# A change to a kernel

A Trainium2 kernel in raw Bass. Each change is traced through the code before it is run; then its result is given, and at the end why.

## The inputs

From the reference program:

~~~python
kernel_name = 'mk_gps_d1_gnn_r8_2ac593'
~~~

The reference program's inputs, by name, type and shape:

~~~text
x: float32 [1250, 512]
src: int32 [21250]
dst: int32 [21250]
L0_gnn_W1: float32 [512, 512]
L0_gnn_b1: float32 [512]
L0_gnn_W2: float32 [512, 512]
L0_gnn_b2: float32 [512]
L0_mix_Wq: float32 [512, 512]
L0_mix_Wkv: float32 [1024, 512]
L0_ffn_ln_scale: float32 [512]
L0_ffn_ln_bias: float32 [512]
L0_ffn_shared_in_w: float32 [2048, 512]
L0_ffn_shared_out_w: float32 [512, 1024]
L0_ffn_shared_out_b: float32 [512]
L0_ffn_expert_in_w: float32 [2048, 512]
L0_ffn_expert_out_weight: float32 [8, 512, 1024]
L0_ffn_expert_out_bias: float32 [8, 512]
L0_ffn_group_gate_w: float32 [2, 512]
L0_ffn_expert_gate_w: float32 [8, 512]
L0_ffn_group_bias: float32 [2]
L0_ffn_expert_bias: float32 [8]
~~~

## The kernel

This version passes the check below. Parts that the changes do not touch are left out, as marked.

~~~python
from contextlib import ExitStack
import numpy as np
import concourse.bass as bass
from concourse import mybir
F32 = mybir.dt.float32
F16 = mybir.dt.float16
I32 = mybir.dt.int32
U32 = mybir.dt.uint32
ALU = mybir.AluOpType
ACT = mybir.ActivationFunctionType
AX = mybir.AxisListType
N_NODES, D, HEADS, HID = 1250, 512, 8, 1024
N_EDGES = 21250
P = 125
T = N_NODES // P
KB = D // 128
HB = HID // 128
EXPERTS, GROUPS, PER_GROUP = 8, 2, 4
GATES = GROUPS + EXPERTS
CHUNKS = N_EDGES // P
HALF = CHUNKS // 2
RING = 4
COLS = [(0, 417), (417, 417), (834, 416)]
# ... lines 24 to 26 left out
JW = 32
U_WK, U_WV, U_WQ, U_W1, U_W2, U_EIN, U_SIN, U_SOUT, U_EXP = 0, 1, 2, 3, 4, 5, 9, 13, 15
N_UNITS = U_EXP + 2 * EXPERTS
LATE = 8
U_LATE = N_UNITS - LATE
SLOT_WK, SLOT_WV, SLOT_WQ, SLOT_W1, SLOT_W2 = 4, 5, 6, 14, 15
SLOT_EIN, SLOT_SIN, SLOT_SOUT, SLOT_LATE = 0, 4, 11, 16 - LATE
S_X = 2.0 ** 8
S_F = 2.0 ** 6
S_W = 2.0 ** 8
S_G = 2.0 ** -4
S_H = 2.0 ** 4
# ... lines 39 to 44 left out
        self.nc, self.at, self.end = nc, start, start + size
    def put(self, name, shape, dt):
        size = int(np.prod(shape[1:])) * (2 if dt == F16 else 4)
        t = self.nc.alloc_sbuf_tensor_at(name, list(shape), dt, offset=self.at, align_bytes=4)
        self.at += (size + 3) // 4 * 4
        assert self.at <= self.end, (name, self.at, self.end)
        return t
def gps_layer(nc, d, out, hid_dram):
    with ExitStack() as ctx:
        base = (nc.sbuf_base + 31) // 32 * 32
# ... lines 55 to 57 left out
        def slots(first, n=1):
            return region(base + first * slot_bytes, n * slot_bytes)
# ... lines 60 to 62 left out
        r_f = region(r_stage.end, T * D * 4)
        r_g = region(r_f.end, 20000)
        small = region(r_g.end, nc.sbuf_usable_end - r_g.end)
# ... lines 66 to 68 left out
        def again(r):
            return region(r.end - size_of[r], size_of[r])
        size_of = {r_f: T * D * 4, r_g: 20000}
        xn = r_f.put("xn", [P, 2, T, D], F16)
        xnT = r_g.put("xnT", [128, 2, KB, N_NODES], F16)
# ... lines 74 to 76 left out
        a_row = r.put("a_row", [P, WIDE + 1], F16)
        band = r.put("band", [P, N_NODES - P + WIDE + 1], F16)
        z1 = r.put("z1", [P, 2, D], F32)
# ... lines 80 to 85 stand in the diff
        dstf = r.put("dstf", [P, CHUNKS + 2], F32)
        dst2 = r.put("dst2", [HALF, 2, P], I32)
# ... lines 88 to 102 left out
        vbuf = r.put("vbuf", [P, 2, D], F32)
# ... lines 104 to 109 left out
        r1T = slots(8, 3).put("r1T", [128, 2, KB, N_NODES], F16)
        ebuf = region(*spare).put("ebuf", [128, 2, D], F32)
# ... lines 112 to 124 stand in the diff
        mask16 = r.put("mask16", [P, T, EXPERTS], F16)
        before = r.put("before", [P, T + 1, EXPERTS], F16)
        oh8 = r.put("oh8", [P, 2, T, EXPERTS], F32)
        tk = r.put("tk", [P, 8, 2 * T], F32)
# ... lines 129 to 141 stand in the diff
        h32_s = r.put("h32_s", [128, 2, 417], F32)
        acc = slots(13).put("acc", [P, 2, D], F32)
        hsh = slots(8, 3).put("hsh", [128, HB, N_NODES], F16)
# ... lines 145 to 149 left out
        heT = again(r_g).put("heT", [128, 2, 2, HB, 128], F16)
        ident = small.put("ident", [128, 128], F16)
# ... lines 152 to 160 stand in the diff
        tabs = small.put("tabs", [1, 32], I32)
        tabf = small.put("tabf", [1, 32], F32)
# ... lines 163 to 168 left out
        node_id = small.put("node_id", [P, T], F32)
        tlo = small.put("tlo", [T, 2], F32)
        pad_row = small.put("pad_row", [128, 1], F32)
        bias9 = small.put("bias9", [EXPERTS + 1, 2, D], F16)
        eidt = small.put("eidt", [1, JW], I32)
        gidx = small.put("gidx", [128, JW], U32)
        sidx = small.put("sidx", [128, JW], U32)
        wsl = small.put("wsl", [128, JW], F32)
        gcur = small.put("gcur", [128, 2], U32)
        scur = small.put("scur", [128, 2], U32)
        ps = ctx.enter_context(nc.psum_tensor("ps", [128, 8, 512], F32))
# ... lines 180 to 183 left out
        b2_in, hid_out, acc_out, pad_out = sem("b2_in"), sem("hid_out"), sem("acc_out"), sem("pad_out")
        const_ok, const2_ok = sem("const_ok"), sem("const2_ok")
        w_scaled = sem("w_scaled")
        w_hi, w_lo = sem("w_hi"), sem("w_lo")
# ... lines 188 to 193 left out
        a_copied, a_turned, adj_out = sem("a_copied"), sem("a_turned"), sem("adj_out")
# ... lines 195 to 197 left out
        xn_hi, xn_lo = sem("xn_hi"), sem("xn_lo")
        xcol_ps, xcol_out = sem("xcol_ps"), sem("xcol_out")
        k_ps, v_ps, k_act, k_done, v_done, kv_used = (
            sem("k_ps"), sem("v_ps"), sem("k_act"), sem("k_done"), sem("v_done"), sem("kv_used"))
# ... lines 202 to 207 left out
        w2_ps, x1_done, zt_ps, ft_act, f_hi, f_lo, gate_ps, lg_done = (
            sem("w2_ps"), sem("x1_done"), sem("zt_ps"), sem("ft_act"), sem("f_hi"), sem("f_lo"),
            sem("gate_ps"), sem("lg_done"))
        ei_ps, ei_sil, ei_mul, ei_hi, ei_lo = (
            sem("ei_ps"), sem("ei_sil"), sem("ei_mul"), sem("ei_hi"), sem("ei_lo"))
        rank_in, rank_ps, hots_ok, slot_ps, slots_ok, cnt_ps, cnt_ok, eid_ok = (
            sem("rank_in"), sem("rank_ps"), sem("hots_ok"), sem("slot_ps"), sem("slots_ok"),
            sem("cnt_ps"), sem("cnt_ok"), sem("eid_ok"))
        si_ps, si_sil, si_mul, si_hi, si_lo = (
            sem("si_ps"), sem("si_sil"), sem("si_mul"), sem("si_hi"), sem("si_lo"))
# ... lines 218 to 222 left out
        sel_ok, sel_exp, identf_ok = sem("sel_ok"), sem("sel_exp"), sem("identf_ok")
# ... lines 224 to 226 left out
        def tiles(eng, step, peeled=1):
            for i in range(peeled):
                step(i)
            with eng.Fori(peeled, T // 2) as i:
                step(i)
        first_units = [(U_WK, SLOT_WK), (U_WV, SLOT_WV), (U_WQ, SLOT_WQ), (U_W1, SLOT_W1), (U_W2, SLOT_W2)]
        def later(i, b, n=1):
            return not isinstance(i, int) or 2 * i + b >= n
# ... lines 235 to 259 left out
        def _(pool):
# ... lines 261 to 292 left out
            def nodes(i, last=False):
                for b in range(2):
                    t = 2 * i + b
                    if not (last and b == 1):
                        node_low(t + 1, 1 - b)
                    pool.wait_ge(k_act, t + 1)
                    pool.sem_inc(passed, 1)
                    pool.tensor_tensor(kbuf[:, b, :], ekey[:, b, :], kbuf[:, b, :], ALU.add).then_inc(k_done, 1)
                    pool.wait_ge(k_done, t + 1)
                    pool.sem_inc(passed, 1)
                    pool.tensor_tensor(ksum[:, :], ksum[:, :], kbuf[:, b, :], ALU.add).then_inc(ksum_c, 1)
                    if isinstance(i, int) and i < 2 and t >= 1:
                        low_part(*first_units[t + 1])
# ... lines 306 to 314 left out
            def add_att(i):
                for b in range(2):
                    t = 2 * i + b
                    pool.tensor_tensor(x_sb[:, t, :], x_sb[:, t, :], b2b[:, :], ALU.add).then_inc(att_added, 1)
# ... lines 319 to 324 left out
            def ein_low(i):
                for b in range(2):
                    for j in range(2):
                        n = 2 * (2 * i + b) + j
                        pool.wait_ge(ei_hi, n + 1)
# ... lines 330 to 336 stand in the diff
                    for c, (at, w) in enumerate(COLS):
                        n = 3 * m2 + c
# ... lines 339 to 345 stand in the diff
            pool.memset(pad0[:, :], 0.0).then_inc(pad_ok, 1)
            pool.wait_ge(hid_out, 16 * T)
            pool.wait_ge(slots_ok, 1)
            def fetch(i, b):
                j = 2 * i + b
                pool.tensor_copy(gcur[:, b:b + 1], gidx[:, bass.ds(j, 1)]).then_inc(idx_ok, 1)
                pool.wait_ge(idx_ok, j + 1)
                pool.sem_inc(passed, 1)
                pool.indirect_dma_start(
                    out=got[:, b, :], out_offset=None, in_=hid_dram[:, :],
                    in_offset=bass.IndirectOffsetOnAxis(ap=gcur[:, b:b + 1], axis=0)).then_inc(got_ok[b], 16)
            def put(i, b):
                j = 2 * i + b
                pool.tensor_copy(scur[:, b:b + 1], sidx[:, bass.ds(j, 1)]).then_inc(idx2_ok, 1)
                pool.wait_ge(idx2_ok, j + 1)
                pool.wait_ge(y_ok, j + 1)
                if later(i, b):
                    pool.wait_ge(added, 16 * j)
                pool.sem_inc(passed, 1)
                pool.indirect_dma_start(
                    out=out[:, :], out_offset=bass.IndirectOffsetOnAxis(ap=scur[:, b:b + 1], axis=0),
                    in_=y[:, b, :], in_offset=None, compute_op=ALU.add).then_inc(added, 16)
# ... lines 368 to 385 left out
        def _(act):
            def split_hi(u, slot, half=None):
                half = u % 2 if half is None else half
                act.wait_ge(stage_in, 16 * (u + 1))
                act.activation(wslots[:, slot, 0, :], stage[:, half, :], ACT.Copy, scale=S_W).then_inc(w_hi, 1)
# ... lines 391 to 399 left out
            act.activation(bias9[:, 0, :], bias_in[:, :], ACT.Copy, scale=S_W).then_inc(bias_hi, 1)
            act.activation(b1s[:, :], b1[:, :], ACT.Copy, scale=S_G).then_inc(par_ok, 1)
            act.activation(lns[:, :, :], lnp[:, :, :], ACT.Copy, scale=S_F).then_inc(par_ok, 1)
# ... lines 403 to 405 left out
            def normal(t, b, reused):
                if reused:
                    act.wait_ge(xn_lo, t - 1)
                act.activation(z1[:, b, :], x_sb[:, t, :], ACT.Identity, scale=r1[:, 6, bass.ds(t, 1)],
# ... lines 410 to 415 stand in the diff
                    if not (last and b == 1):
                        normal(t + 1, 1 - b, later(i, b))
                    end = act.value_load(tabs[0:1, bass.ds(t + 1, 1)], min_val=1, max_val=T * (HALF + 1))
                    act.wait_ge(hot_used, end + RING)
                    if later(i, b):
# ... lines 421 to 430 stand in the diff
                        act.wait_ge(kv_used, t - 1)
                    act.activation(ekey[:, b, :], ps[0:P, 3, :], ACT.Relu,
                                   scale=-1 / (S_X * S_W)).then_inc(k_neg, 1)
# ... lines 434 to 451 stand in the diff
                nodes(i)
            nodes(T // 2 - 1, last=True)
            def queries(i):
                for m2 in range(2):
                    for c, (at, w) in enumerate(COLS):
                        n = 3 * m2 + c
                        bank = [0, 1, 2, 3, 6, 7][n]
# ... lines 459 to 461 left out
                        act.activation(ebuf[:, n % 2, 0:w], ps[:, bank, 0:w], ACT.Relu,
                                       scale=-1 / (S_X * S_W)).then_inc(q_neg, 1)
                        act.activation(qT[:, 2 * i + m2, at:at + w], ps[:, bank, 0:w], ACT.Relu,
                                       scale=1 / (S_X * S_W))
# ... lines 466 to 540 left out
            act.wait_ge(hid_out, 16 * (T - 2))
            store_hidden(T - 2, 0)
# ... lines 543 to 579 stand in the diff
                    t = 2 * i + b
                    act.wait_ge(so_done, t + 1)
                    act.dma_start(out[bass.ds(t * P, P), :], acc[:, b, :]).then_inc(acc_out, 16)
# ... lines 583 to 588 stand in the diff
                if later(i, b, 2):
                    act.wait_ge(ex_ps, j - 1)
                act.activation(heT[:, b, 0, :, :], ps16[:, 4 + 2 * b, :].rearrange("p (h n) -> p h n", h=HB),
                               ACT.Copy).then_inc(ht_hi, 1)
            def weighted(i, b):
# ... lines 594 to 597 left out
                act.activation(y[:, b, :], ps[:, b, :], ACT.Copy, scale=wsl[:, bass.ds(j, 1)]).then_inc(y_ok, 1)
# ... lines 599 to 612 left out
        def _(dve):
            steps = [0]
            def link(ins):
                steps[0] += 1
                ins.then_inc(dve_c, 1)
                dve.wait_ge(dve_c, steps[0])
            def split_lo(u, slot, half=None):
                half = u % 2 if half is None else half
                dve.wait_ge(w_hi, u + 1)
                dve.scalar_tensor_tensor(out=wslots[:, slot, 1, :], in0=stage[:, half, :], scalar=S_W,
                                         in1=wslots[:, slot, 0, :], op0=ALU.mult, op1=ALU.subtract)\
                   .then_inc(w_lo, 1)
# ... lines 625 to 789 left out
            def norm2(i):
                for b in range(2):
# ... lines 792 to 806 left out
                    dve.tensor_tensor(fT[:, 1, :, bass.ds(t * P, P)], ft[:, b, :, :],
                                      fT[:, 0, :, bass.ds(t * P, P)], ALU.subtract).then_inc(f_lo, 1)
                    if isinstance(i, int) and i == 0:
                        split_lo(U_SOUT + b, SLOT_SOUT + b)
            tiles(dve, norm2, peeled=2)
# ... lines 812 to 821 stand in the diff
                return ap.broadcast_to((P, T, n))
            pg = PER_GROUP
# ... lines 824 to 940 stand in the diff
                for b in range(2):
                    t = 2 * i + b
# ... lines 943 to 945 left out
                    dve.scalar_tensor_tensor(out=acc[:, b, :], in0=ps[0:P, 6 + b, :], scalar=1 / (S_H * S_W),
                                             in1=x_sb[:, t, :], op0=ALU.mult, op1=ALU.add).then_inc(so_done, 1)
# ... lines 948 to 967 left out
        def _(pe):
            def product(out_ap, left, right, blocks, start=True, stop=True):
                for k in range(blocks):
                    for lh, rh in ((0, 0), (0, 1), (1, 0)):
                        ins = pe.matmul(out_ap, left(lh, k), right(rh, k), start=start and k + lh + rh == 0,
                                        stop=stop and k == blocks - 1 and lh == 1)
                return ins
            def weight(slot, h, k, at=0, n=512):
                return wslots[:, slot, h, k * 512 + at:k * 512 + at + n] if isinstance(at, int) else \
                    wslots[:, slot, h, bass.ds(at + k * 512, n)]
# ... lines 978 to 985 left out
            def state(t, b, first):
                pe.wait_ge(k_done, t + 1)
                pe.wait_ge(v_done, t + 1)
                for a in range(KB):
                    ins = pe.matmul(ps[:, 5, a * 128:(a + 1) * 128], kbuf[:, b, a * 128:(a + 1) * 128],
# ... lines 991 to 997 stand in the diff
                        pe.wait_ge(a_copied, t)
                    for c in range(3):
                        at = N_NODES - P + c * 417
                        pe.matmul(ps[0:P, c, 0:417], ident[0:P, 0:P], band[:, bass.ds(at - t * P, 417)],
                                  start=True, stop=True)
                    first = pe.value_load(tabs[0:1, bass.ds(t, 1)], min_val=0, max_val=T * (HALF + 1))
                    end = pe.value_load(tabs[0:1, bass.ds(t + 1, 1)], min_val=1, max_val=T * (HALF + 1))
                    with pe.Fori(first, end) as v:
                        pe.wait_ge(hot_ready, v + 1)
                        for q in range(2):
                            place = (v % RING) * 2 + q
                            for c in range(3):
                                ins = pe.matmul(ps[0:P, c, 0:417], hot_dst[:, place, 0:P],
# ... lines 1011 to 1042 stand in the diff
                ins = pe.matmul(ps[:, 4, 2 * a:2 * a + 2], ksum[:, a * 128:(a + 1) * 128], onesf[0:P, :],
                                start=True, stop=True)
            ins.then_inc(ksum_ps, 1)
            pe.wait_ge(adj_out, T)
            pe.wait_ge(k_act, T)
            pe.wait_ge(v_done, T)
            pe.wait_ge(w_lo, U_WQ + 1)
# ... lines 1050 to 1117 left out
            def norm2(i):
                for b in range(2):
# ... lines 1120 to 1122 left out
                    product(ps[0:P, 4 + b, :], lambda h, k: r1T[:, h, k, bass.ds(t * P, P)],
                            lambda h, k: weight(SLOT_W2, h, k), KB).then_inc(w2_ps, 1)
                    if later(i, b):
                        gates(t - 1, 1 - b, later(i, b, 2))
                        ein(t - 1, later(i, b, 2))
                    turn2(t, b, later(i, b))
# ... lines 1129 to 1147 stand in the diff
                        if not first or n >= 3:
                            pe.wait_ge(si_mul, 6 * u + n - 2)
                        for half in range(2):
                            ins = product(
                                ps[:, 2 * c + half, 0:w],
                                lambda h, k: wslots[:, SLOT_SIN + u, h,
# ... lines 1154 to 1162 stand in the diff
                ins = pe.matmul(ps[0:EXPERTS, [6, 7, 0][t // 4], (t % 4) * P:(t % 4 + 1) * P], mask16[:, t, :],
                                ident[0:P, 0:P], start=True, stop=True)
            ins.then_inc(cnt_ps, 1)
            pe.wait_ge(cnt_ok, 3)
            pe.wait_ge(si_lo, 24)
            pe.wait_ge(w_lo, U_SOUT + 2)
# ... lines 1169 to 1256 left out
~~~

## The check

Each version is built for the chip and then run in the instruction-level simulator with its race detector on. The run must end, and the outputs must be finite and agree with the reference within bounds. A version can fail by a data race, a semaphore race, a deadlock, NaN or inf, wrong values, a read of memory that it has not written, or a refusal by the build. The simulator fills memory that was never written with NaN and refuses most reads of bytes that still belong to an earlier tile.

## Change 1, to the kernel above

~~~diff
--- before.py
+++ after.py
@@ -80,6 +80,8 @@
         ekey = r.put("ekey", [P, 2, D], F32)
         ksum = r.put("ksum", [P, D], F32)
         bias_in = r.put("bias_in", [EXPERTS + 1, D], F32)
+        b1 = r.put("b1", [128, KB], F32)
+        lnp = r.put("lnp", [128, 2, KB], F32)
         srci = r.put("srci", [P, CHUNKS], I32)
         dsti = r.put("dsti", [P, CHUNKS], I32)
         srcf = r.put("srcf", [P, CHUNKS + 2], F32)
@@ -112,13 +114,12 @@
         att = region(*spare).put("att", [P, 2, D], F32)
         rbuf = region(*spare).put("rbuf", [128, 2, 417], F32)
         adjT = region(r_q.end - 424, 3 * slot_bytes + 424).put("adjT", [P, T, N_NODES], F16)
-        fT = again(r_f).put("fT", [128, 2, KB, N_NODES], F16)
+        r = again(r_f)
+        fT = r.put("fT", [128, 2, KB, N_NODES], F16)
+        lg = r.put("lg", [P, T, GATES], F32)
         r = again(r_g)
         z2 = r.put("z2", [P, 2, D], F32)
         ft = r.put("ft", [128, 2, KB, P], F32)
-        hot_p = r.put("hot_p", [P, 2 * T, 128], F16)
-        hot_j = r.put("hot_j", [P, 2 * T, 4, JW], F16)
-        lg = r.put("lg", [P, T, GATES], F32)
         identf = r.put("identf", [128, 128], F32)
         r = region(*spare)
         cntT = r.put("cntT", [EXPERTS + 1, N_NODES], F16)
@@ -129,13 +130,15 @@
         r = slots(14)
         sil = r.put("sil", [P, 2, D], F32)
         h32 = r.put("h32", [P, 2, D], F32)
-        r = slots(8, 2)
+        r = slots(14, 2)
         rt = r.put("rt", [P, 12, T, EXPERTS], F32)
         iop = r.put("iop", [128, 128], F32)
         thr = r.put("thr", [P, JW + 1], F32)
         ge16 = r.put("ge16", [P, 2 * T, JW + 1], F16)
         c16 = r.put("c16", [P, 2 * T], F16)
         padw = r.put("padw", [128, JW], F32)
+        hot_p = r.put("hot_p", [P, 2 * T, 128], F16)
+        hot_j = r.put("hot_j", [P, 2 * T, 4, JW], F16)
         he = slots(13).put("he", [P, 2, 2, HID], F16)
         r = slots(13)
         sil_s = r.put("sil_s", [128, 2, 417], F32)
@@ -152,9 +155,7 @@
         tri = small.put("tri", [128, 128], F16)
         ones = small.put("ones", [128, 128], F16)
         onesf = small.put("onesf", [128, 2], F32)
-        b1 = small.put("b1", [128, KB], F32)
         b1s = small.put("b1s", [128, KB], F32)
-        lnp = small.put("lnp", [128, 2, KB], F32)
         lns = small.put("lns", [128, 2, KB], F32)
         gw = small.put("gw", [128, KB, GATES], F32)
         gb = small.put("gb", [P, GATES], F32)
@@ -330,7 +331,7 @@
                         pool.tensor_tensor(he[:, b, 1, j * 512:(j + 1) * 512], h32[:, j, :],
                                            he[:, b, 0, j * 512:(j + 1) * 512], ALU.subtract).then_inc(ei_lo, 1)
             tiles(pool, ein_low)
-            pool.wait_ge(w2_ps, T)
+            pool.wait_ge(ei_lo, 2 * T)
             pool.iota(iop[:, :], [[1, 128]], base=0, channel_multiplier=0, **exact).then_inc(const2_ok, 1)
             def sin_low(u):
                 for m2 in range(2):
@@ -339,7 +340,6 @@
                         pool.wait_ge(si_hi, 6 * u + n + 1)
                         pool.tensor_tensor(hsl[:, 2 * u + m2, at:at + w], h32_s[:, n % 2, 0:w],
                                            hsh[:, 2 * u + m2, at:at + w], ALU.subtract).then_inc(si_lo, 1)
-            pool.wait_ge(slots_ok, 1)
             with pool.Fori(0, 4) as u:
                 sin_low(u)
             pool.wait_ge(si_ps, 24)
@@ -410,6 +410,11 @@
                                bias=r1[:, 7, bass.ds(t, 1)]).then_inc(z1_ok, 1)
                 act.wait_ge(z1_ok, t + 1)
                 act.activation(xn[:, 0, t, :], z1[:, b, :], ACT.Copy).then_inc(xn_hi, 1)
+            def node_columns(t):
+                act.wait_ge(xcol_ps, t + 1)
+                act.activation(xnT[:, :, :, bass.ds(t * P, P)],
+                               ps[:, 6:8, 0:4 * P].rearrange("p a (k n) -> p a k n", k=KB),
+                               ACT.Copy).then_inc(xcol_out, 1)
             def nodes(i, last=False):
                 for b in range(2):
                     t = 2 * i + b
@@ -421,10 +426,6 @@
                         act.wait_ge(a_turned, t)
                     act.activation(a_row[:, 0:WIDE].rearrange("p (c w) -> p c w", c=3),
                                    ps[0:P, 0:3, 0:417], ACT.Copy).then_inc(a_copied, 1)
-                    act.wait_ge(xcol_ps, t + 1)
-                    act.activation(xnT[:, :, :, bass.ds(t * P, P)],
-                                   ps[:, 6:8, 0:4 * P].rearrange("p a (k n) -> p a k n", k=KB),
-                                   ACT.Copy).then_inc(xcol_out, 1)
                     act.wait_ge(k_ps, t + 1)
                     if later(i, b, 2):
                         act.wait_ge(ksum_c, t - 1)
@@ -434,18 +435,21 @@
                     act.activation(kbuf[:, b, :], ps[0:P, 3, :], ACT.Relu, scale=1 / (S_X * S_W))
                     act.wait_ge(k_neg, t + 1)
                     act.activation(ekey[:, b, :], ekey[:, b, :], ACT.Exp, scale=-1.0).then_inc(k_act, 1)
-                    act.wait_ge(v_ps, t + 1)
-                    act.activation(vbuf[:, b, :], ps[0:P, 4, :], ACT.Copy,
-                                   scale=1 / (S_X * S_W * N_NODES)).then_inc(v_done, 1)
                     act.wait_ge(a_turned, t + 1)
                     v = ps16[0:P, 6:8, 0:640].rearrange("p a (s c) -> p a s c", c=128)[:, :, :, 0:P]
                     o = adjT[:, :, bass.ds(t * P, P)].rearrange("p (a s) c -> p a s c", a=2)
                     act.activation(o, v, ACT.Copy).then_inc(adj_out, 1)
+                    act.wait_ge(v_ps, t + 1)
+                    act.activation(vbuf[:, b, :], ps[0:P, 4, :], ACT.Copy,
+                                   scale=1 / (S_X * S_W * N_NODES)).then_inc(v_done, 1)
+                    if not (last and b == 1):
+                        node_columns(t + 1)
                     if isinstance(i, int) and i < 2 and t >= 1:
                         scale_and_split_hi(*first_units[t + 1])
             scale_and_split_hi(*first_units[0])
             normal(0, 0, False)
             scale_and_split_hi(*first_units[1])
+            node_columns(0)
             nodes(0)
             nodes(1)
             with act.Fori(2, T // 2 - 1) as i:
@@ -543,37 +547,43 @@
             ein_high(T - 1, 1, 0)
             ein_silu(T - 1, 1, 1, True)
             ein_high(T - 1, 1, 1)
-            for u in range(2):
-                split_hi(U_EXP + u, u)
             store_hidden(T - 1, 1)
+            act.wait_ge(hid_out, 16 * T)
+            def expert_units(u, n):
+                for q in range(n):
+                    split_hi(2 * u + (U_EXP + q), 2 * u + q, (U_EXP + q) % 2)
+            def sin(u, m2, c):
+                at, w = COLS[c]
+                n = 3 * m2 + c
+                act.wait_ge(si_ps, 6 * u + n + 1)
+                if not isinstance(u, int) or u or n >= 2:
+                    act.wait_ge(si_mul, 6 * u + n - 1)
+                act.activation(sil_s[:, n % 2, 0:w], ps[:, 2 * c, 0:w], ACT.Silu,
+                               scale=1 / (S_F * S_W)).then_inc(si_sil, 1)
+                act.wait_ge(si_mul, 6 * u + n + 1)
+                act.activation(hsh[:, 2 * u + m2, at:at + w], h32_s[:, n % 2, 0:w], ACT.Copy).then_inc(si_hi, 1)
+            sin(0, 0, 0)
             act.wait_ge(sel_ok, 1)
             act.activation(rt[:, 2, :, 0:PER_GROUP], rt[:, 1, :, 0:PER_GROUP], ACT.Exp).then_inc(sel_exp, 1)
-            act.wait_ge(hid_out, 16 * T)
-            act.wait_ge(slots_ok, 1)
-            act.wait_ge(eid_ok, 1)
-            def sin(u, first):
-                split_hi(U_EXP + 2 + u, 2 + u)
-                for m2 in range(2):
-                    for c, (at, w) in enumerate(COLS):
-                        n = 3 * m2 + c
-                        act.wait_ge(si_ps, 6 * u + n + 1)
-                        if not first or n >= 2:
-                            act.wait_ge(si_mul, 6 * u + n - 1)
-                        act.activation(sil_s[:, n % 2, 0:w], ps[:, 2 * c, 0:w], ACT.Silu,
-                                       scale=1 / (S_F * S_W)).then_inc(si_sil, 1)
-                        act.wait_ge(si_mul, 6 * u + n + 1)
-                        act.activation(hsh[:, 2 * u + m2, at:at + w], h32_s[:, n % 2, 0:w], ACT.Copy)\
-                            .then_inc(si_hi, 1)
-            sin(0, True)
-            with act.Fori(1, 4) as u:
-                sin(u, False)
+            sin(0, 0, 1)
+            sin(0, 0, 2)
+            expert_units(0, 2)
+            for c in range(3):
+                sin(0, 1, c)
+            with act.Fori(1, 3) as u:
+                expert_units(u, 2)
+                for n in range(6):
+                    sin(u, n // 3, n % 3)
+            expert_units(3, 1)
+            for n in range(6):
+                sin(3, n // 3, n % 3)
             act.wait_ge(cnt_ps, 1)
             for g, n in ((0, 4), (1, 4), (2, 2)):
                 act.activation(cntT[0:EXPERTS, g * 500:g * 500 + n * P], ps[0:EXPERTS, [6, 7, 0][g], 0:n * P],
                                ACT.Copy, scale=S_H).then_inc(cnt_ok, 1)
             act.wait_ge(pad_ok, 1)
             act.dma_start(out[N_NODES:N_NODES + 128, :], pad0[:, :]).then_inc(pad_out, 16)
-            for u in range(6, 2 * EXPERTS - LATE):
+            for u in range(7, 2 * EXPERTS - LATE):
                 split_hi(U_EXP + u, u)
             def sout(i):
                 for b in range(2):
@@ -583,6 +593,7 @@
             with act.Fori(0, T // 2) as i:
                 sout(i)
             act.wait_ge(acc_out, 16 * T)
+            act.wait_ge(slots_ok, 1)
             def turned_hi(i, b):
                 j = 2 * i + b
                 act.wait_ge(tr_ps, j + 1)
@@ -812,10 +823,6 @@
             logits(T - 1)
             for j in range(2):
                 ein_product(T - 1, 1, j, True)
-            for u in range(2):
-                split_lo(U_EXP + u, u)
-            dve.wait_ge(const2_ok, 1)
-            dve.wait_ge(lg_done, T)
             def plane(k, n=EXPERTS):
                 return rt[:, k, :, 0:n]
             def wide(ap, n):
@@ -824,117 +831,153 @@
             in1st, in2nd, best = rt[:, 0, :, 0:1], rt[:, 0, :, 1:2], rt[:, 0, :, 2:3]
             second, total, inv = rt[:, 0, :, 3:4], rt[:, 0, :, 4:5], rt[:, 0, :, 5:6]
             c1, c2 = rt[:, 0, :, 6:7], rt[:, 0, :, 7:8]
-            link(dve.tensor_tensor(in2nd, lg[:, :, 1:2], lg[:, :, 0:1], ALU.is_gt))
-            link(dve.tensor_scalar(in1st, in2nd, -1.0, 1.0, ALU.mult, ALU.add))
-            link(dve.tensor_tensor(plane(3, pg), lg[:, :, 2:2 + pg], wide(in1st, pg), ALU.mult))
-            link(dve.tensor_tensor(plane(4, pg), lg[:, :, 2 + pg:2 + 2 * pg], wide(in2nd, pg), ALU.mult))
-            link(dve.tensor_tensor(plane(3, pg), plane(3, pg), plane(4, pg), ALU.add))
-            link(dve.tensor_reduce(best, plane(3, pg), AX.X, ALU.max))
-            dve.tensor_tensor(plane(1, pg), plane(3, pg), wide(best, pg), ALU.subtract).then_inc(sel_ok, 1)
-            link(dve.tensor_scalar(rt[:, 5, 0, 0:pg], iop[0:P, 0:pg], -1.0, float(pg), ALU.mult, ALU.add))
             rank4 = rt[:, 5, 0:1, 0:pg].broadcast_to((P, T, pg))
-            dve.wait_ge(sel_exp, 1)
-            link(dve.tensor_reduce(total, plane(2, pg), AX.X, ALU.add))
-            link(dve.reciprocal(inv, total))
-            link(dve.tensor_tensor(plane(2, pg), plane(2, pg), wide(inv, pg), ALU.mult))
+            slot_f, j_f, p_f, lo_f = tk[:, 0, :], tk[:, 1, :], tk[:, 2, :], tk[:, 3, :]
             def choose(probs, value, hot):
                 link(dve.tensor_reduce(value, probs, AX.X, ALU.max))
                 link(dve.tensor_tensor(hot, probs, wide(value, pg), ALU.is_equal))
                 link(dve.tensor_tensor(hot, hot, rank4, ALU.mult))
                 link(dve.tensor_reduce(total, hot, AX.X, ALU.max))
                 link(dve.tensor_tensor(hot, hot, wide(total, pg), ALU.is_equal))
-            choose(plane(2, pg), best, plane(3, pg))
-            link(dve.scalar_tensor_tensor(out=plane(6, pg), in0=plane(3, pg), scalar=-2.0, in1=plane(2, pg),
-                                          op0=ALU.mult, op1=ALU.add))
-            choose(plane(6, pg), second, plane(4, pg))
-            link(dve.tensor_tensor(total, best, second, ALU.add))
-            link(dve.tensor_scalar(total, total, 1e-8, None, ALU.add))
-            link(dve.reciprocal(inv, total))
-            link(dve.tensor_tensor(c1, best, inv, ALU.mult))
-            link(dve.tensor_tensor(c2, second, inv, ALU.mult))
-            for k in range(2):
-                dve.tensor_tensor(oh8[:, k, :, 0:pg], plane(3 + k, pg), wide(in1st, pg), ALU.mult)
-                link(dve.tensor_tensor(oh8[:, k, :, pg:], plane(3 + k, pg), wide(in2nd, pg), ALU.mult))
-            link(dve.tensor_tensor(mask16[:, :, :], oh8[:, 0, :, :], oh8[:, 1, :, :], ALU.add))
-            link(dve.memset(before[:, 0, :], 0.0))
-            for t in range(T):
-                link(dve.tensor_tensor(before[:, t + 1, :], before[:, t, :], mask16[:, t, :], ALU.add))
-            dve.nop().then_inc(rank_in, 1)
-            dve.memset(cntT[:, :], S_H)
-            link(dve.tensor_scalar(thr[:, :], iop[0:P, 0:JW + 1], 128.0, None, ALU.mult))
-            dve.nop().then_inc(const2_ok, 1)
-            dve.wait_ge(rank_ps, 1)
-            taken = rt[:, 7, :, :].rearrange("p t e -> p (t e)").rearrange("p (e k) -> p e k", e=EXPERTS)
-            link(dve.tensor_tensor(
-                taken, ps[0:P, 6, 128:136].rearrange("p (e k) -> p e k", k=1).broadcast_to((P, EXPERTS, T)),
-                thr[:, 0:T].rearrange("p (e k) -> p e k", e=1).broadcast_to((P, EXPERTS, T)), ALU.is_gt))
-            n_e, incl, start_e, ones8 = rt[:, 8, 0, :], rt[:, 8, 1, :], rt[:, 8, 2, :], rt[:, 8, 3, :]
-            link(dve.tensor_reduce(n_e, taken, AX.X, ALU.add))
-            link(dve.tensor_scalar(n_e, n_e, 1.0, None, ALU.max))
-            link(dve.memset(ones8, 1.0))
-            link(dve.tensor_tensor_scan(incl, ones8, n_e, 0.0, ALU.mult, ALU.add))
-            link(dve.tensor_tensor(start_e, incl, n_e, ALU.subtract))
-            eids = rt[0:1, 10:12, :, :].rearrange("p a t e -> p (a t e)")
-            hits = ge16[0:1, 0:8, :].rearrange("p a b -> p (a b)")[:, 0:JW * (EXPERTS - 1)]\
-                .rearrange("p (j e) -> p j e", j=JW)
-            link(dve.tensor_tensor(
-                hits, rt[0:1, 8, 2:3, 1:EXPERTS].broadcast_to((1, JW, EXPERTS - 1)),
-                iop[0:1, 0:JW].rearrange("p (j e) -> p j e", e=1).broadcast_to((1, JW, EXPERTS - 1)), ALU.is_le))
-            link(dve.tensor_reduce(eids[:, 0:JW], hits, AX.X, ALU.add))
-            dve.tensor_copy(eidt[:, :], eids[:, 0:JW]).then_inc(eid_ok, 1)
-            link(dve.tensor_scalar(rt[:, 8, 4, :], start_e, 128.0, None, ALU.mult))
-            link(dve.tensor_tensor(plane(6), ps[0:P, 6, 0:T * EXPERTS].rearrange("p (t e) -> p t e", t=T),
-                                   rt[:, 8, 4:5, :].broadcast_to((P, T, EXPERTS)), ALU.add))
-            slot_f, j_f, p_f, lo_f = tk[:, 0, :], tk[:, 1, :], tk[:, 2, :], tk[:, 3, :]
-            for k in range(2):
-                link(dve.tensor_tensor(plane(7), oh8[:, k, :, :], plane(6), ALU.mult))
-                link(dve.tensor_reduce(slot_f[:, k * T:(k + 1) * T], plane(7), AX.X, ALU.add))
-            link(dve.tensor_tensor(ge16[:, :, :],
-                                   slot_f.rearrange("p (n j) -> p n j", j=1).broadcast_to((P, 2 * T, JW + 1)),
-                                   thr[:, :].rearrange("p (n j) -> p n j", n=1).broadcast_to((P, 2 * T, JW + 1)),
-                                   ALU.is_ge))
-            link(dve.tensor_reduce(j_f, ge16[:, :, 1:], AX.X, ALU.add))
-            link(dve.scalar_tensor_tensor(out=p_f, in0=j_f, scalar=-128.0, in1=slot_f, op0=ALU.mult, op1=ALU.add))
-            dve.tensor_tensor(hot_p[:, :, :],
-                              iop[0:P, :].rearrange("p (n j) -> p n j", n=1).broadcast_to((P, 2 * T, 128)),
-                              p_f.rearrange("p (n j) -> p n j", j=1).broadcast_to((P, 2 * T, 128)), ALU.is_equal)
-            link(dve.tensor_tensor(hot_j[:, :, 3, :], ge16[:, :, 0:JW], ge16[:, :, 1:], ALU.subtract))
-            link(dve.tensor_copy(tk[:, 4, 0:T].rearrange("p (t o) -> p t o", o=1), c1))
-            link(dve.tensor_copy(tk[:, 4, T:2 * T].rearrange("p (t o) -> p t o", o=1), c2))
-            link(dve.tensor_copy(c16[:, :], tk[:, 4, :]))
-            link(dve.tensor_tensor(lo_f, tk[:, 4, :], c16[:, :], ALU.subtract))
-            def spread(ap):
-                return ap.rearrange("p (n j) -> p n j", j=1).broadcast_to((P, 2 * T, JW))
-            for k in range(2):
-                half = slice(k * T, (k + 1) * T)
-                dve.tensor_tensor(hot_j[:, half, 0, :], hot_j[:, half, 3, :],
-                                  node_id[:, :].rearrange("p (n j) -> p n j", j=1).broadcast_to((P, T, JW)), ALU.mult)
-            dve.tensor_tensor(hot_j[:, :, 1, :], hot_j[:, :, 3, :], spread(c16[:, :]), ALU.mult)
-            dve.tensor_tensor(hot_j[:, :, 2, :], hot_j[:, :, 3, :], spread(lo_f), ALU.mult).then_inc(hots_ok, 1)
-            dve.wait_ge(slot_ps, 1)
-            node_s, whi_s, wlo_s, full_s = (ps[:, 7, JW * k:JW * (k + 1)] for k in range(4))
-            dve.tensor_copy(gidx[:, :], node_s)
-            link(dve.tensor_scalar(wsl[:, :], wlo_s, 1 / (S_H * S_W), None, ALU.mult))
-            link(dve.scalar_tensor_tensor(out=wsl[:, :], in0=whi_s, scalar=1 / (S_H * S_W), in1=wsl[:, :],
-                                          op0=ALU.mult, op1=ALU.add))
-            link(dve.tensor_scalar(padw[:, 0:JW], full_s, -1.0, 1.0, ALU.mult, ALU.add))
-            dve.scalar_tensor_tensor(out=sidx[:, :], in0=padw[:, 0:JW], scalar=pad_row[:, :], in1=node_s,
-                                     op0=ALU.mult, op1=ALU.add).then_inc(slots_ok, 1)
-            def sin(u, first):
-                split_lo(U_EXP + 2 + u, 2 + u)
-                for m2 in range(2):
-                    for c, (at, w) in enumerate(COLS):
-                        n = 3 * m2 + c
-                        dve.wait_ge(si_sil, 6 * u + n + 1)
-                        if not first or n >= 2:
-                            dve.wait_ge(si_lo, 6 * u + n - 1)
-                        dve.scalar_tensor_tensor(out=h32_s[:, n % 2, 0:w], in0=ps[:, 2 * c + 1, 0:w],
-                                                 scalar=S_H / (S_F * S_W), in1=sil_s[:, n % 2, 0:w],
-                                                 op0=ALU.mult, op1=ALU.mult).then_inc(si_mul, 1)
-            sin(0, True)
-            with dve.Fori(1, 4) as u:
-                sin(u, False)
-            for u in range(6, 2 * EXPERTS - LATE):
+            def choose_group():
+                dve.wait_ge(const2_ok, 1)
+                dve.wait_ge(lg_done, T)
+                dve.wait_ge(ei_mul, 2 * T)
+                dve.wait_ge(w2_ps, T)
+                link(dve.tensor_tensor(in2nd, lg[:, :, 1:2], lg[:, :, 0:1], ALU.is_gt))
+                link(dve.tensor_scalar(in1st, in2nd, -1.0, 1.0, ALU.mult, ALU.add))
+                link(dve.tensor_tensor(plane(3, pg), lg[:, :, 2:2 + pg], wide(in1st, pg), ALU.mult))
+                link(dve.tensor_tensor(plane(4, pg), lg[:, :, 2 + pg:2 + 2 * pg], wide(in2nd, pg), ALU.mult))
+                link(dve.tensor_tensor(plane(3, pg), plane(3, pg), plane(4, pg), ALU.add))
+                link(dve.tensor_reduce(best, plane(3, pg), AX.X, ALU.max))
+                dve.tensor_tensor(plane(1, pg), plane(3, pg), wide(best, pg), ALU.subtract).then_inc(sel_ok, 1)
+            def choose_experts():
+                link(dve.tensor_scalar(rt[:, 5, 0, 0:pg], iop[0:P, 0:pg], -1.0, float(pg), ALU.mult, ALU.add))
+                dve.wait_ge(sel_exp, 1)
+                link(dve.tensor_reduce(total, plane(2, pg), AX.X, ALU.add))
+                link(dve.reciprocal(inv, total))
+                link(dve.tensor_tensor(plane(2, pg), plane(2, pg), wide(inv, pg), ALU.mult))
+                choose(plane(2, pg), best, plane(3, pg))
+                link(dve.scalar_tensor_tensor(out=plane(6, pg), in0=plane(3, pg), scalar=-2.0, in1=plane(2, pg),
+                                              op0=ALU.mult, op1=ALU.add))
+                choose(plane(6, pg), second, plane(4, pg))
+                link(dve.tensor_tensor(total, best, second, ALU.add))
+                link(dve.tensor_scalar(total, total, 1e-8, None, ALU.add))
+                link(dve.reciprocal(inv, total))
+                link(dve.tensor_tensor(c1, best, inv, ALU.mult))
+                link(dve.tensor_tensor(c2, second, inv, ALU.mult))
+                for k in range(2):
+                    dve.tensor_tensor(oh8[:, k, :, 0:pg], plane(3 + k, pg), wide(in1st, pg), ALU.mult)
+                    link(dve.tensor_tensor(oh8[:, k, :, pg:], plane(3 + k, pg), wide(in2nd, pg), ALU.mult))
+                link(dve.tensor_tensor(mask16[:, :, :], oh8[:, 0, :, :], oh8[:, 1, :, :], ALU.add))
+            def count_choices():
+                link(dve.memset(before[:, 0, :], 0.0))
+                for t in range(T):
+                    link(dve.tensor_tensor(before[:, t + 1, :], before[:, t, :], mask16[:, t, :], ALU.add))
+                dve.nop().then_inc(rank_in, 1)
+                dve.memset(cntT[:, :], S_H)
+                link(dve.tensor_scalar(thr[:, :], iop[0:P, 0:JW + 1], 128.0, None, ALU.mult))
+                dve.nop().then_inc(const2_ok, 1)
+            def place_choices():
+                dve.wait_ge(rank_ps, 1)
+                taken = rt[:, 7, :, :].rearrange("p t e -> p (t e)").rearrange("p (e k) -> p e k", e=EXPERTS)
+                link(dve.tensor_tensor(
+                    taken, ps[0:P, 6, 128:136].rearrange("p (e k) -> p e k", k=1).broadcast_to((P, EXPERTS, T)),
+                    thr[:, 0:T].rearrange("p (e k) -> p e k", e=1).broadcast_to((P, EXPERTS, T)), ALU.is_gt))
+                n_e, incl, start_e, ones8 = rt[:, 8, 0, :], rt[:, 8, 1, :], rt[:, 8, 2, :], rt[:, 8, 3, :]
+                link(dve.tensor_reduce(n_e, taken, AX.X, ALU.add))
+                link(dve.tensor_scalar(n_e, n_e, 1.0, None, ALU.max))
+                link(dve.memset(ones8, 1.0))
+                link(dve.tensor_tensor_scan(incl, ones8, n_e, 0.0, ALU.mult, ALU.add))
+                link(dve.tensor_tensor(start_e, incl, n_e, ALU.subtract))
+                eids = rt[0:1, 10:12, :, :].rearrange("p a t e -> p (a t e)")
+                hits = ge16[0:1, 0:8, :].rearrange("p a b -> p (a b)")[:, 0:JW * (EXPERTS - 1)]\
+                    .rearrange("p (j e) -> p j e", j=JW)
+                link(dve.tensor_tensor(
+                    hits, rt[0:1, 8, 2:3, 1:EXPERTS].broadcast_to((1, JW, EXPERTS - 1)),
+                    iop[0:1, 0:JW].rearrange("p (j e) -> p j e", e=1).broadcast_to((1, JW, EXPERTS - 1)), ALU.is_le))
+                link(dve.tensor_reduce(eids[:, 0:JW], hits, AX.X, ALU.add))
+                dve.tensor_copy(eidt[:, :], eids[:, 0:JW]).then_inc(eid_ok, 1)
+                link(dve.tensor_scalar(rt[:, 8, 4, :], start_e, 128.0, None, ALU.mult))
+                link(dve.tensor_tensor(plane(6), ps[0:P, 6, 0:T * EXPERTS].rearrange("p (t e) -> p t e", t=T),
+                                       rt[:, 8, 4:5, :].broadcast_to((P, T, EXPERTS)), ALU.add))
+                for k in range(2):
+                    link(dve.tensor_tensor(plane(7), oh8[:, k, :, :], plane(6), ALU.mult))
+                    link(dve.tensor_reduce(slot_f[:, k * T:(k + 1) * T], plane(7), AX.X, ALU.add))
+            def slot_rows():
+                link(dve.tensor_tensor(ge16[:, :, :],
+                                       slot_f.rearrange("p (n j) -> p n j", j=1).broadcast_to((P, 2 * T, JW + 1)),
+                                       thr[:, :].rearrange("p (n j) -> p n j", n=1).broadcast_to((P, 2 * T, JW + 1)),
+                                       ALU.is_ge))
+                link(dve.tensor_reduce(j_f, ge16[:, :, 1:], AX.X, ALU.add))
+                link(dve.scalar_tensor_tensor(out=p_f, in0=j_f, scalar=-128.0, in1=slot_f, op0=ALU.mult, op1=ALU.add))
+                dve.tensor_tensor(hot_p[:, :, :],
+                                  iop[0:P, :].rearrange("p (n j) -> p n j", n=1).broadcast_to((P, 2 * T, 128)),
+                                  p_f.rearrange("p (n j) -> p n j", j=1).broadcast_to((P, 2 * T, 128)), ALU.is_equal)
+            def slot_columns():
+                link(dve.tensor_tensor(hot_j[:, :, 3, :], ge16[:, :, 0:JW], ge16[:, :, 1:], ALU.subtract))
+                link(dve.tensor_copy(tk[:, 4, 0:T].rearrange("p (t o) -> p t o", o=1), c1))
+                link(dve.tensor_copy(tk[:, 4, T:2 * T].rearrange("p (t o) -> p t o", o=1), c2))
+                link(dve.tensor_copy(c16[:, :], tk[:, 4, :]))
+                link(dve.tensor_tensor(lo_f, tk[:, 4, :], c16[:, :], ALU.subtract))
+                def spread(ap):
+                    return ap.rearrange("p (n j) -> p n j", j=1).broadcast_to((P, 2 * T, JW))
+                for k in range(2):
+                    half = slice(k * T, (k + 1) * T)
+                    dve.tensor_tensor(hot_j[:, half, 0, :], hot_j[:, half, 3, :],
+                                      node_id[:, :].rearrange("p (n j) -> p n j", j=1).broadcast_to((P, T, JW)), ALU.mult)
+                dve.tensor_tensor(hot_j[:, :, 1, :], hot_j[:, :, 3, :], spread(c16[:, :]), ALU.mult)
+                dve.tensor_tensor(hot_j[:, :, 2, :], hot_j[:, :, 3, :], spread(lo_f), ALU.mult).then_inc(hots_ok, 1)
+            def slot_tables():
+                dve.wait_ge(slot_ps, 1)
+                node_s, whi_s, wlo_s, full_s = (ps[:, 7, JW * k:JW * (k + 1)] for k in range(4))
+                dve.tensor_copy(gidx[:, :], node_s)
+                link(dve.tensor_scalar(wsl[:, :], wlo_s, 1 / (S_H * S_W), None, ALU.mult))
+                link(dve.scalar_tensor_tensor(out=wsl[:, :], in0=whi_s, scalar=1 / (S_H * S_W), in1=wsl[:, :],
+                                              op0=ALU.mult, op1=ALU.add))
+                link(dve.tensor_scalar(padw[:, 0:JW], full_s, -1.0, 1.0, ALU.mult, ALU.add))
+                dve.scalar_tensor_tensor(out=sidx[:, :], in0=padw[:, 0:JW], scalar=pad_row[:, :], in1=node_s,
+                                         op0=ALU.mult, op1=ALU.add).then_inc(slots_ok, 1)
+            def expert_units(u, n):
+                for q in range(n):
+                    split_lo(2 * u + (U_EXP + q), 2 * u + q, (U_EXP + q) % 2)
+            def sin(u, m2, c):
+                at, w = COLS[c]
+                n = 3 * m2 + c
+                dve.wait_ge(si_sil, 6 * u + n + 1)
+                if not isinstance(u, int) or u or n >= 2:
+                    dve.wait_ge(si_lo, 6 * u + n - 1)
+                dve.scalar_tensor_tensor(out=h32_s[:, n % 2, 0:w], in0=ps[:, 2 * c + 1, 0:w],
+                                         scalar=S_H / (S_F * S_W), in1=sil_s[:, n % 2, 0:w],
+                                         op0=ALU.mult, op1=ALU.mult).then_inc(si_mul, 1)
+            sin(0, 0, 0)
+            choose_group()
+            sin(0, 0, 1)
+            choose_experts()
+            sin(0, 0, 2)
+            expert_units(0, 2)
+            sin(0, 1, 0)
+            count_choices()
+            sin(0, 1, 1)
+            sin(0, 1, 2)
+            expert_units(1, 2)
+            sin(1, 0, 0)
+            place_choices()
+            sin(1, 0, 1)
+            slot_rows()
+            sin(1, 0, 2)
+            slot_columns()
+            for c in range(3):
+                sin(1, 1, c)
+            expert_units(2, 2)
+            sin(2, 0, 0)
+            slot_tables()
+            for n in range(1, 6):
+                sin(2, n // 3, n % 3)
+            expert_units(3, 1)
+            for n in range(6):
+                sin(3, n // 3, n % 3)
+            for u in range(7, 2 * EXPERTS - LATE):
                 split_lo(U_EXP + u, u)
             dve.wait_ge(si_lo, 24)
             def sout(i):
@@ -991,7 +1034,16 @@
                                     vbuf[:, b, a * 128:(a + 1) * 128], start=first and a == 0, stop=True,
                                     skip_group_check=True)
                 ins.then_inc(kv_used, 1)
-            def nodes(i):
+            def node_columns(t, first=False):
+                pe.wait_ge(xn_lo, t + 1)
+                if not first:
+                    pe.wait_ge(adj_out, t)
+                for h in range(2):
+                    for k in range(KB):
+                        ins = pe.matmul(ps[:, 6 + h, k * P:(k + 1) * P], xn[:, h, t, k * 128:(k + 1) * 128],
+                                        ident[0:P, 0:P], start=True, stop=True)
+                ins.then_inc(xcol_ps, 1)
+            def nodes(i, last=False):
                 for b in range(2):
                     t = 2 * i + b
                     if later(i, b):
@@ -1011,32 +1063,35 @@
                                                 hot_src[:, place, c * 417:(c + 1) * 417], start=False, stop=True,
                                                 skip_group_check=True)
                         ins.then_inc(hot_used, 1)
-                    pe.wait_ge(xn_lo, t + 1)
+                    pe.wait_ge(xcol_out, t + 1)
                     if later(i, b):
-                        pe.wait_ge(adj_out, t)
-                    for h in range(2):
-                        for k in range(KB):
-                            ins = pe.matmul(ps[:, 6 + h, k * P:(k + 1) * P], xn[:, h, t, k * 128:(k + 1) * 128],
-                                            ident[0:P, 0:P], start=True, stop=True)
-                    ins.then_inc(xcol_ps, 1)
-                    if later(i, b):
-                        state(t - 1, 1 - b, isinstance(i, int) and t == 1)
-                    pe.wait_ge(xcol_out, t + 1)
-                    for bank, s, done, free in ((3, SLOT_WK, k_ps, k_act), (4, SLOT_WV, v_ps, v_done)):
-                        if not later(i, b):
-                            pe.wait_ge(w_lo, (U_WK if s == SLOT_WK else U_WV) + 1)
-                        else:
-                            pe.wait_ge(free, t)
-                        product(ps[0:P, bank, :], lambda h, k: xnT[:, h, k, bass.ds(t * P, P)],
-                                lambda h, k: weight(s, h, k), KB).then_inc(done, 1)
+                        pe.wait_ge(k_act, t)
+                    else:
+                        pe.wait_ge(w_lo, U_WK + 1)
+                    product(ps[0:P, 3, :], lambda h, k: xnT[:, h, k, bass.ds(t * P, P)],
+                            lambda h, k: weight(SLOT_WK, h, k), KB).then_inc(k_ps, 1)
                     pe.wait_ge(a_copied, t + 1)
                     for s in range(T):
                         ins = pe.transpose(ps16[0:P, 6 + s // 5, (s % 5) * 128:(s % 5) * 128 + P],
                                            a_row[:, s * P:(s + 1) * P], ident[0:P, 0:P])
                     ins.then_inc(a_turned, 1)
+                    if later(i, b):
+                        pe.wait_ge(v_done, t)
+                    else:
+                        pe.wait_ge(w_lo, U_WV + 1)
+                    product(ps[0:P, 4, :], lambda h, k: xnT[:, h, k, bass.ds(t * P, P)],
+                            lambda h, k: weight(SLOT_WV, h, k), KB).then_inc(v_ps, 1)
+                    if later(i, b):
+                        state(t - 1, 1 - b, isinstance(i, int) and t == 1)
+                    if not (last and b == 1):
+                        node_columns(t + 1)
             pe.wait_ge(const_ok, 17)
             pe.sem_inc(hot_used, RING)
-            tiles(pe, nodes)
+            node_columns(0, first=True)
+            nodes(0)
+            with pe.Fori(1, T // 2 - 1) as i:
+                nodes(i)
+            nodes(T // 2 - 1, last=True)
             state(T - 1, 1, False)
             pe.wait_ge(ksum_c, T)
             for a in range(KB):
@@ -1129,19 +1184,9 @@
             tiles(pe, norm2, peeled=2)
             gates(T - 1, 1, True)
             ein(T - 1, True)
+            pe.wait_ge(w_lo, U_SIN + 4)
             pe.wait_ge(ei_mul, 2 * T)
-            pe.wait_ge(rank_in, 1)
-            pe.matmul(ps[0:P, 6, 0:T * EXPERTS], ones[0:P, 0:P], before[:, 0:T, :], start=True, stop=False)
-            pe.matmul(ps[0:P, 6, 0:T * EXPERTS], tri[0:P, 0:P], mask16[:, :, :], start=False, stop=True)
-            pe.matmul(ps[0:P, 6, 128:128 + EXPERTS], ones[0:P, 0:P], before[:, T, :], start=True, stop=True)\
-              .then_inc(rank_ps, 1)
-            pe.wait_ge(hots_ok, 1)
-            for n in range(2 * T):
-                ins = pe.matmul(ps[:, 7, 0:4 * JW], hot_p[:, n, :], hot_j[:, n, :, :], start=n == 0,
-                                stop=n == 2 * T - 1)
-            ins.then_inc(slot_ps, 1)
-            pe.wait_ge(w_lo, U_SIN + 4)
-            def sin(u, first):
+            def sin(u, first=False):
                 for m2 in range(2):
                     for c, (at, w) in enumerate(COLS):
                         n = 3 * m2 + c
@@ -1154,9 +1199,20 @@
                                                     ((m2 * 2 + half) * KB + k) * 128:((m2 * 2 + half) * KB + k + 1) * 128],
                                 lambda h, k: fT[:, h, k, at:at + w], KB)
                         ins.then_inc(si_ps, 1)
-            sin(0, True)
-            with pe.Fori(1, 4) as u:
-                sin(u, False)
+            sin(0, first=True)
+            pe.wait_ge(rank_in, 1)
+            pe.matmul(ps[0:P, 6, 0:T * EXPERTS], ones[0:P, 0:P], before[:, 0:T, :], start=True, stop=False)
+            pe.matmul(ps[0:P, 6, 0:T * EXPERTS], tri[0:P, 0:P], mask16[:, :, :], start=False, stop=True)
+            pe.matmul(ps[0:P, 6, 128:128 + EXPERTS], ones[0:P, 0:P], before[:, T, :], start=True, stop=True)\
+              .then_inc(rank_ps, 1)
+            sin(1)
+            pe.wait_ge(hots_ok, 1)
+            for n in range(2 * T):
+                ins = pe.matmul(ps[:, 7, 0:4 * JW], hot_p[:, n, :], hot_j[:, n, :, :], start=n == 0,
+                                stop=n == 2 * T - 1)
+            ins.then_inc(slot_ps, 1)
+            with pe.Fori(2, 4) as u:
+                sin(u)
             pe.wait_ge(slots_ok, 1)
             pe.wait_ge(si_mul, 24)
             for t in range(T):
~~~

### Trace

1. The diff in order.
 - `b1` (16 B) and `lnp` (32 B) move from `small` into the early region `r`.
 - `lg` (400 B) moves from `r_g` to behind `fT` in `r_f`; `hot_p` and `hot_j` leave `r_g`, so `identf` slides down.
 - The `rt` group moves from `slots(8, 2)` to `slots(14, 2)` and takes in `hot_p`, `hot_j`.
 - Pool: the wait before `iota` becomes `ei_lo`; the `slots_ok` wait before `sin_low` goes.
 - ACT nodes: `node_columns` is split out and runs one tile ahead; V is read after the `adjT` copy.
 - ACT `sin`: starts earlier, with `expert_units` between; `eid_ok` goes and `slots_ok` moves behind `acc_out`.
 - DVE: routing is cut into functions between the `sin` pieces.
 - PE: new node order (banks 3 to 7), rank and slot products placed after `sin(0)` and `sin(1)`.

2. Space. `r_f` has 10·512·4 = 20480 B; `fT` takes 2·4·1250·2 = 20000, `lg` 10·10·4 = 400, total 20400. Each slot holds two halves of 2048 fp16, 8192 B, so `slots(14, 2)` has 16384. Sum: `rt` 3840, `iop` 512, `thr` 132, `ge16` 1320, `c16` 40, `padw` 128, `hot_p` 5120, `hot_j` 5120 = 16212. It fits with 172 B to spare. `r` grows by 48 B; its total cannot be formed, because lines 88-102 are left out.

3. Moved `b1`, `lnp`: the printed readers are the ACT copies into `b1s` and `lns`, ahead of the node phase. Their loads are in left-out lines, under the same names. No printed line reads them once later tenants arrive.

4. `lg` over the tail of `xn`. Does a live `xn` byte remain? `lg` is filled by `logits`, after the gates, when `fT` already overlays `xn`. The choice phase waits `lg_done` T. Closed.

5. `identf` now sits at 8096..8608 of `r_g`, and `heT` spans 0..8192. Could `heT` destroy it too soon? `heT` is filled from `ps16` transposes in the expert phase, fp16 data, with `ident` the fp16 identity in `small`. The fp32 identity belongs with `z2` and `ft`. Its exact readers are left out; nothing printed reads it late.

6. Slot 14 before `rt`: `sil` 0..4096, `h32` 4096..8192. `iop` at 3840..4352 straddles both. Pool waits `ei_lo` 2T = 20; each `ei_lo` follows `ei_hi`, which follows the DVE product that read `sil`. So all readers of both are done. DVE's `choose_group` waits `const2_ok` 1, hence those too, and also `ei_mul` 20. `hot_p` (5972..11092) and `hot_j` reach slot 15, the `W2` weights: `dve.wait_ge(w2_ps, T)` closes it.

7. Later tenants of slots 14 and 15 are late expert units. ACT now has `act.wait_ge(slots_ok, 1)` after `acc_out`. `slots_ok` comes after `slot_ps`, so PE has read `hot_p` and `hot_j`. The `eidt` copy, whose `eid_ok` ACT no longer awaits, is earlier on DVE, followed by linked operations that DVE waits for; the Trainium skill states DVE's queue is strict FIFO. ACT does not read `eidt` in any printed line. The other late writers are left out.

8. PE nodes, t = 0: `node_columns(0, first=True)` waits `xn_lo` 1, fills banks 6 and 7, `xcol_ps` 1. ACT, after `normal(0, 0, False)`, waits that and gives `xcol_out` 1. PE: bands and hots in banks 0-2, `xcol_out` 1, K in bank 3, `a_copied` 1, transposes to 6/7, V in bank 4, then `node_columns(1)`, which waits `xn_lo` 2 and `adj_out` 1.
 ACT: `normal(1)`, `a_copied` 1, K, `a_turned` 1, `adj_out` 1, `v_ps` 1, `v_done` 1, then `xcol_ps` 2. Pool runs `node_low(1)` before its own `k_act` 1 wait, so `xn_lo` 2 arrives. No cycle.

9. t = 1: PE waits `k_act` 1 and `v_done` 1, then `state(0, 0, True)` waits `k_done` 1. `start` is true only there. In the middle, t = 5, ACT waits `kv_used` 4; PE issued `state(3)` at the end of tile 4. `vbuf[:, 1]` is rewritten after that same wait. Last: t = 9 skips `node_columns(10)` on both engines; `state(8)` and then `state(9)` run. Both count ten columns. Before `ksum` reuses bank 4, `state(9)` has waited `v_done` 10.

10. Is bank 6/7 ever touched by two engines? PE writes transposes only after `xcol_out` t+1 and new columns only after `adj_out` t+1. Closed by those waits. The Trainium skill says PE matmuls complete in program order, so `xcol_ps` on the last one suffices.

11. Entry to `sin`. `sil_s`, `h32_s` lie in slot 13 with `he`. ACT waits `hid_out` 160 before `sin(0, 0, 0)`, and DVE writes `h32_s` only after `si_sil`. `hsh` covers slots 8-10, the old `r1T`; ACT writes it after `si_ps` 1, and PE's W2 products precede that. PE banks 0-5: `ei_mul` 20 covers the ein readers, and DVE's `x1_done` work precedes it in order.

12. `hsl` is written by Pool without `slots_ok` now. Does it cover routing buffers? Its placement is left out (145-149). Its 20000 B equal `r_g`, and the diff empties `r_g` of exactly `lg`, `hot_p` and `hot_j`, but that remains inference. If it is `r_g`, then `si_hi` 1 implies `si_ps` 1, past the transposes and gates.

13. Interleave. DVE: `sin` n=0, `choose_group`, `sel_ok`; ACT after n=0 waits `sel_ok`, gives `sel_exp`, then n=1. DVE handles n=1 after `si_sil` 2, then `choose_experts`. n=2 waits `si_lo` 1 from Pool. ACT n=2 finishes on `si_mul` 3, then units 15 and 16; DVE follows with `w_hi` 16, 17. ACT units 17, 18 come after `si_mul` 6, DVE's after its n=5, with 15 and 16 already released. Units 19, 20 and 21 follow likewise; 22 is in the `range(7, 8)` loop on both. The stage half `(U_EXP + q) % 2` matches the parity of 2u+15+q.

14. Slots 4-7 hold SIN weights. Units 19 and 20 enter slots 4 and 5 after ACT finishes u=1, `si_ps` 12, when PE has finished both slots. Unit 21 enters slot 6 after `si_ps` 18; 22 enters slot 7 after 24. DVE's halves follow `w_hi`. Slots 0-3, old EIN weights, are written after `si_ps` 3. Closed.

15. PE: `sin(0)` needs at most `si_mul` 3. `rank_in` comes after DVE n=3, whose `si_ps` 4 is already issued. `sin(1)` needs `si_mul` 4..9. DVE gives 7, waits `rank_ps` (issued before `sin(1)`), gives 8, 9, then `hots_ok`. DVE's counts 10-12 need `si_ps` 10-12, issued at `si_mul` 7-9. PE then waits `hots_ok`, writes bank 7, `slot_ps`, and `sin(2)` from `si_mul` 10. DVE's u=2, n=0 needs `si_ps` 13, after `slot_ps`; `slot_tables` follows. No cycle.

16. Banks 6 and 7 lie outside `sin`'s 0-5. The counts reuse 6, 7 and 0 after `slots_ok` and `si_mul` 24. `pad0` is no longer directly behind `slots_ok`, but `si_ps` 24 needs `si_mul` 21, which DVE gives after `slot_tables`.

17. Weighing. No printed line leads to a fault. The riskiest new access is `rt`/`iop` in slot 14 over `sil`/`h32`, closed by `pool.wait_ge(ei_lo, 2 * T)` with `dve.wait_ge(const2_ok, 1)`. What stays open is the unseen placement of `hsl`, where a race would appear, and the unseen total of `r`. The forecast is a pass.

Verdict before the run: it passes the check (chance of passing: 86 in 100).

### Result

The version passed the check.

## Why change 1 passed

A near version failed with a data race:

~~~text
RaceCondition: Single-core race (core 0)
WRITE(iop_104) without proper synchronization with prior op READ(h32_102) which is Pool instruction #96, but this WRITE is only synchronized with Pool instructions through #95.
Prior Instruction I-425 :  PL TensorTensor wait:S[ei_hi]>=R[Pool_tmp_422] out=[dt.float16@he_111_set+3072:[[4096, 125], [1, 512]]] in=[dt.float32@h32_102_set:[[1024, 125], [1, 512]], dt.float16@he_111_set+2048:[[4096, 125], [1, 512]]] op=AluOpType.subtract  update:S[ei_lo]++1
Current Instruction I-433 :  PL Iota wait:S[w2_ps]>=10 out=[dt.float32@iop_104_set:[[128, 128], [1, 128]]] pattern=[[1, 128]] base=0 channel_multiplier=0  update:S[const2_ok]++1
~~~

From that version to this one:

~~~diff
--- before.py
+++ after.py
@@ -332,5 +332,5 @@
                                            he[:, b, 0, j * 512:(j + 1) * 512], ALU.subtract).then_inc(ei_lo, 1)
             tiles(pool, ein_low)
-            pool.wait_ge(w2_ps, T)
+            pool.wait_ge(ei_lo, 2 * T)
             pool.iota(iop[:, :], [[1, 128]], base=0, channel_multiplier=0, **exact).then_inc(const2_ok, 1)
             def sin_low(u):
@@ -843,4 +843,6 @@
                 dve.wait_ge(const2_ok, 1)
                 dve.wait_ge(lg_done, T)
+                dve.wait_ge(ei_mul, 2 * T)
+                dve.wait_ge(w2_ps, T)
                 link(dve.tensor_tensor(in2nd, lg[:, :, 1:2], lg[:, :, 0:1], ALU.is_gt))
                 link(dve.tensor_scalar(in1st, in2nd, -1.0, 1.0, ALU.mult, ALU.add))
~~~

The easiest place to break is the new home of `iop`. With `r = slots(14, 2)`, `rt` takes 12·10·8·4 = 3840 B, so `iop` fills 3840..4352. `sil` ends at 4096 and `h32` starts there, so `iop` overlaps both. The last reader of `h32` is Pool's own subtraction in `ein_low`.

The near version kept `pool.wait_ge(w2_ps, T)`, which says nothing about that subtraction. Its message names the pair: the Iota I-433 writes `iop` while the `h32` read of I-425, Pool instruction #96, is covered only through #95. The message supplies the rule: Pool program order does not count as completion. The GPSIMD page likewise says that completion does not hold back the next Pool instruction.

`pool.wait_ge(ei_lo, 2 * T)` waits for 20 increments, two per tile; I-425 reads `h32` from its first element and writes `he` at +3072, so it is the last tile's `j` = 0 subtraction and gives the nineteenth. Before the change `iop` stood in `slots(8, 2)`, clear of `h32`, so placement protected it and `w2_ps` covered the `r1T` readers.

The iota no longer carries `w2_ps`, so `choose_group` states it with `dve.wait_ge(w2_ps, T)` for `hot_p` and `hot_j`, which reach the W2 slot. `dve.wait_ge(ei_mul, 2 * T)` states the order for `sil`. A version with `pool.wait_ge(ei_lo, 2 * T)` but without those two waits is not run.

On a chip. No chip run of this version is shown, and a pass in the simulator leaves that open.

The trace in hindsight. The forecast was right. Step 6 decided it: it found `iop` at 3840..4352 across `sil` and `h32`, and closed the overlap with `ei_lo` 20, the wait whose absence the near version reports. Its `w2_ps` closure for slot 15 also holds. Recounted: the group sums to 16212 of 16384 B, and the `si_mul` waits of `sin(0)` and `sin(1)` end at 3 and 9.



Steps 2, 3, 5 and 12 rest partly on left-out lines: the total of `r`, the loads of `b1` and `lnp`, the readers of `identf`, and the placement and size of `hsl`. The passing run settles for the checker that the build fits and that no race arises there.

To carry over. When a buffer moves onto memory that the same Pool engine was still reading, check that a wait that covers that last reader's completion, or an explicit drain, precedes the new write, and that the wait it replaces is still made wherever other moved buffers need it.
